# A change to a kernel

A Trainium2 kernel in raw Bass. Each change is traced through the code before it is run; then its result is given, and at the end why.

## The inputs

From the reference program:

~~~python
kernel_name = 'mk_vit_tower_cls_d2_tok_img1024_r4_af2195'
~~~

The reference program's inputs, by name, type and shape:

~~~text
x: float32 [32, 3, 96, 96]
cls_tok: float32 [1, 1, 256]
L0_tok_W: float32 [768, 256]
L0_tok_b: float32 [256]
L0_attn_Wq: float32 [256, 256]
L0_attn_bq: float32 [256]
L0_attn_Wk: float32 [256, 256]
L0_attn_bk: float32 [256]
L0_attn_Wv: float32 [256, 256]
L0_attn_bv: float32 [256]
L0_attn_dist_emb: float32 [511, 16]
L0_attn_Wo: float32 [256, 256]
L0_attn_bo: float32 [256]
L0_attn_ln_gamma: float32 [256]
L0_attn_ln_beta: float32 [256]
L0_ffn_ln1_g: float32 [256]
L0_ffn_ln1_b: float32 [256]
L0_ffn_ln2_g: float32 [256]
L0_ffn_ln2_b: float32 [256]
L0_ffn_Wq: float32 [256, 256]
L0_ffn_bq: float32 [256]
L0_ffn_Wk: float32 [256, 256]
L0_ffn_bk: float32 [256]
L0_ffn_Wv: float32 [256, 256]
L0_ffn_bv: float32 [256]
L0_ffn_Wo: float32 [256, 256]
L0_ffn_bo: float32 [256]
L0_ffn_Wr: float32 [256, 8]
L0_ffn_br: float32 [8]
L0_ffn_e_w1: float32 [8, 256, 1024]
L0_ffn_e_b1: float32 [8, 1024]
L0_ffn_e_w2: float32 [8, 1024, 256]
L0_ffn_e_b2: float32 [8, 256]
L1_attn_Wq: float32 [256, 256]
L1_attn_bq: float32 [256]
L1_attn_Wk: float32 [256, 256]
L1_attn_bk: float32 [256]
L1_attn_Wv: float32 [256, 256]
L1_attn_bv: float32 [256]
L1_attn_Wo: float32 [256, 256]
L1_attn_bo: float32 [256]
L1_attn_m: float32 [16]
L1_ffn_qw: float32 [256, 256]
L1_ffn_qb: float32 [256]
L1_ffn_kw: float32 [256, 64]
L1_ffn_kb: float32 [64]
L1_ffn_vw: float32 [256, 64]
L1_ffn_vb: float32 [64]
L1_ffn_ow: float32 [256, 256]
L1_ffn_ob: float32 [256]
L1_ffn_gate_w: float32 [256, 8]
L1_ffn_w1: float32 [8, 256, 512]
L1_ffn_w2: float32 [8, 512, 256]
L1_ffn_norm1_w: float32 [256]
L1_ffn_norm2_w: float32 [256]
~~~

## The kernel

This version passes the check below. Parts that the changes do not touch are left out, as marked.

~~~python
from contextlib import ExitStack
import numpy as np
import concourse.bass as bass
from concourse import mybir
F32 = mybir.dt.float32
I32, U32 = mybir.dt.int32, mybir.dt.uint32
ALU = mybir.AluOpType
ACT = mybir.ActivationFunctionType
AX = mybir.AxisListType
IMAGES, PER = 32, 3
GROUPS = -(-IMAGES // PER)
PATCH, SIDE = 16, 6
SEQ = SIDE * SIDE + 1
TOK = PER * SEQ
E, HEADS, HD = 256, 16, 16
CT = E // 128
HC = HEADS // CT
PK = 3 * PATCH * PATCH // 128
K0, K1 = (SEQ + 1) // 2, SEQ // 2
HS = SEQ * HEADS
# ... lines 21 to 24 left out
EXPERTS = 8
F0, F1 = 1024, 512
CAPACITY = int(1.25 * IMAGES * SEQ * 2 / EXPERTS)
LAST_REAL = (IMAGES - (GROUPS - 1) * PER) * SEQ
# ... lines 29 to 34 stand in the diff
MASKED = -1e30
ROWS = ["a_bo", "a_g", "a_b", "f_bo", "l_bq", "l_bk", "l_bv", "l_bo", "g_ob", "g_n1", "g_n2"]
COLS = ["a_bq", "a_bk", "a_bv", "f_g1", "f_b1", "f_g2", "f_b2", "f_bq", "f_bk", "f_bv",
# ... lines 38 to 40 left out
def build_tower(nc, A):
    ctx = ExitStack()
    with ctx:
        def sb(name, shape, dtype=F32):
            return ctx.enter_context(nc.sbuf_tensor("sb_" + name, shape, dtype))
        def sem(name):
            return ctx.enter_context(nc.semaphore(name))
        bank = [ctx.enter_context(nc.psum_tensor(f"bank{i}", [128, 512], F32)) for i in range(8)]
        ident = sb("ident", [128, 128])
        head_of_row = sb("head_of_row", [128, HC])
        third_of_head = sb("third_of_head", [TOK, HEADS])
        causal = sb("causal", [TOK, SEQ])
        of_image = sb("of_image", [TOK, PER])
        same_head = sb("same_head", [128, 128])
# ... lines 55 to 67 stand in the diff
        wtok = sb("wtok", [128, PK, E])
        base = sb("base", [TOK, E])
        relq = sb("relq", [128, REL, HC])
        relk = sb("relk", [128, REL, HC])
# ... lines 72 to 79 stand in the diff
        def col(name, c):
# ... lines 81 to 87 stand in the diff
        GATE = sb("GATE", [TOK, GROUPS, EXPERTS])
        slot = sb("slot", [TOK, EXPERTS, GROUPS], U32)
        entry = sb("entry", [TOK, EXPERTS, GROUPS, 2])
        plan_f = sb("plan_f", [1, 2, 3, EXPERTS + 1])
        plan = sb("plan", [1, 2, 3, EXPERTS + 1], I32)
# ... lines 93 to 106 stand in the diff
        SUM_dram = nc.dram_tensor("SUM_dram", [GROUPS * TOK + TILE, E], F32, kind="Internal").ap()
        LIST_dram = [nc.dram_tensor(f"LIST_dram{i}", [EXPERTS * SLOTS[i], 2], F32, kind="Internal").ap()
                     for i in range(2)]
        rel_scratch = {n: nc.dram_tensor("scratch_" + n, [2, TOK, REL * HEADS], F32, kind="Internal").ap()
                       for n in ("q", "k")}
        def of_group(t, g, width=E):
            return t[:, bass.ds(g * width, width)]
        DVE_LINKS = {"rel": 10, "causal": 7, "gqa": 8}
        POOL_LINKS = {"rel": 2, "causal": 2, "gqa": 2}
        def attention(tag, banks, same_buffers=None):
# ... lines 117 to 122 left out
            for n, shape in dict(
                    xin=[TOK, E], h0=[TOK, E], res=[TOK, E], hold=[TOK, E], work=[TOK, E], work2=[TOK, E],
                    xT=[128, CT, TOK], qT=[128, CT, TOK], kT=[128, CT, TOK], qM=[128, CT, PER, TOK],
                    kB=[128, CT, TOK, HC], vB=[TOK, PER, E], sc=[TOK, HS], pr=[TOK, HS],
# ... lines 127 to 131 left out
            for n in ("x3", "xin", "xT_psum", "xT", "qk_psum", "v_psum", "qT", "kT", "qM", "kB", "vB", "s_psum",
                      "shifted", "exped", "probs", "pT_psum", "pT", "c_psum", "cx", "cT_psum", "cT", "o_psum",
                      "stat", "rstd", "stat2", "rstd2", "in2", "bias_in", "done", "dve", "pool"):
                L["s_" + n] = sem(f"{tag}_{n}")
            return L
        a1 = attention("rel", bank[0:4])
# ... lines 138 to 143 stand in the diff
        nT = sb("nT", [128, CT, TOK])
        gT = sb("gT", [128, CT, TOK])
        ln = dict(b=bank[0:4])
        kb_flat = a1["kB"][:].rearrange("p c t h -> p (c t h)")
# ... lines 148 to 154 left out
        for n in ("stat", "rstd", "xin", "xT_psum", "xT", "qkv_psum", "qkv", "squares", "norm2", "norm", "qn",
                  "km", "qT_psum", "qT", "kv_psum", "kv", "cT_psum", "cT", "o_psum", "bias_in", "done", "dve",
                  "pool"):
            ln["s_" + n] = sem("cos_" + n)
        LN_LINKS = 2
        s_const = sem("s_const")
        s_patch = sem("s_patch")
        s_tok = sem("s_tok")
        s_qe_psum = sem("s_qe_psum")
        s_qe = sem("s_qe")
        s_qe_out = [sem(f"s_qe_out{i}") for i in range(2)]
        s_rel_in = sem("s_rel_in")
        s_relsum = sem("s_relsum")
        s_nT_psum = sem("s_nT_psum")
        s_nT = sem("s_nT")
        s_log = sem("s_log")
        s_lg = sem("s_lg")
        s_scale = sem("s_scale")
        s_scale2 = sem("s_scale2")
        s_gT_psum = sem("s_gT_psum")
        s_gT = sem("s_gT")
        s_glog = sem("s_glog")
        s_glg = sem("s_glg")
# ... lines 178 to 184 stand in the diff
        s_tie_listed = sem("s_tie_listed")
# ... lines 186 to 192 stand in the diff
        s_shifted0 = sem("s_shifted0")
        s_y_sum = sem("s_y_sum")
        s_links = sem("s_links")
        RING = 4
# ... lines 197 to 201 left out
        s_fin_stat = sem("s_fin_stat")
        s_fin_rstd = sem("s_fin_rstd")
        s_fin = sem("s_fin")
        s_out = sem("s_out")
        s_fin_pool = sem("s_fin_pool")
        fin = dict(st=sb("fin_st", [TOK, GROUPS, 6]), mv=sb("fin_mv", [TOK, GROUPS, 2]),
                              va=sb("fin_va", [TOK, GROUPS]), rs=sb("fin_rs", [TOK, GROUPS]))
        loads = [(ident, A["c_ident"]), (head_of_row, A["c_head_of_row"]), (third_of_head, A["c_third"]),
# ... lines 210 to 216 stand in the diff
        carriers = [0]
        def idle_element():
            carriers[0] += 1
            return idle[0:1, carriers[0] - 1:carriers[0]]
        def carry_dve():
            nc.vector.memset(idle_element(), 0.0)
        def carry_pool():
# ... lines 224 to 265 stand in the diff
                    .then_inc(s_weights[b], 16)
                eng.dma_start(b_dn[b][:], A["eb2"][bass.ds(e, 1)].rearrange("o n -> (o n)").partition_broadcast(TILE))\
                    .then_inc(s_weights[b], 16)
        @block.sync
        def _(sp):
            for dst, src in loads:
                sp.dma_start(dst[:], src[:]).then_inc(s_const, 16)
            sp.dma_start(rows[:].rearrange("p r e -> p (r e)"),
                         A["rows"].rearrange("r e -> (r e)").partition_broadcast(TOK)).then_inc(s_const, 16)
            sp.dma_start(br0[:], A["br0"].partition_broadcast(TOK)).then_inc(s_const, 16)
            def send_relative(n):
                for i, way in enumerate(("q", "k")):
                    sp.wait_ge(s_qe, 6 * n + 3 * i + 3)
                    dst = rel_scratch[way][0]
                    sp.dma_start(dst, qe[:, i, :]).then_inc(s_qe_out[i], 16)
                for i, way in enumerate(("q", "k")):
                    sp.wait_ge(s_qe_out[i], 16 * (n + 1))
                    src = rel_scratch[way]
                    wide = REL * HEADS
                    for j in range(PER):
# ... lines 286 to 290 left out
                        dst = relb[j * SEQ:(j + 1) * SEQ, i, :]
                        if way == "k":
                            dst = dst.rearrange("p (r h) -> p r h", h=HEADS)
                        sp.dma_start(dst, bass.AP(tensor=src.tensor, offset=at, ap=ap)).then_inc(s_rel_in, 16)
            def relative_block(n, last=False):
                if not last:
                    sp.wait_ge(s_tok, n + 1)
                    at = bass.ds(n + 1, 1)
                    sp.dma_start(patches, A["xT"][at].rearrange("o p k t -> p (o k) t")).then_inc(s_patch, 16)
# ... lines 300 to 305 stand in the diff
            relative_block(GROUPS - 1, last=True)
            def lists(M):
                i_ = M["i"]
                sp.wait_ge(M["s_plan"], 1)
                sp.wait_ge(M["s_listed"], 16 * 2 * GROUPS)
                if M is m0:
                    more = sp.value_load(ties[0:1, 0:1], min_val=0, max_val=EXPERTS * IMAGES * SEQ)
# ... lines 313 to 336 stand in the diff
            def groups_of(t, lo, hi):
                return t[:, lo * E:hi * E].rearrange("t (g e) -> t g e", e=E)
            lists(m0)
# ... lines 340 to 345 stand in the diff
            sp.dma_start(A["out"], H[:]).then_inc(s_out, 16)
            sp.wait_ge(s_out, 16)
        @block.tensor
        def _(pe):
            def transpose_in(L, n):
# ... lines 351 to 354 left out
                last.then_inc(L["s_xT_psum"], 1)
# ... lines 356 to 364 left out
            def project_values(L, n, p):
                pe.wait_ge(L["s_x3"], L["at"] + n + 1)
                for j in range(PER):
                    dst = (L["b"][0][0:TOK, j * E:(j + 1) * E] if j < 2 else L["b"][3][0:TOK, 0:E])
# ... lines 369 to 371 left out
            def scores(L, n):
                pe.wait_ge(L["s_kB"], L["at"] + n + 1)
                pe.wait_ge(L["s_qM"], L["at"] + n + 1)
                for b, (lo, hi) in enumerate(((0, K0), (K0, SEQ))):
                    dst = L["b"][1 + b][0:TOK, 0:(hi - lo) * HEADS].rearrange("p (k h) -> p k h", h=HEADS)
                    for j in range(PER):
                        for c in range(CT):
                            last = nc.tensor.matmul(dst[:, :, c * HC:(c + 1) * HC], L["qM"][:, c, j, :],
                                                    L["kB"][:, c, j * SEQ + lo:j * SEQ + hi, :],
                                                    start=(j == 0 and c == 0), stop=(j == PER - 1 and c == CT - 1),
                                                    skip_group_check=True)
                last.then_inc(L["s_s_psum"], 1)
            def transpose_probs(L, n):
                pe.wait_ge(L["s_probs"], L["at"] + n + 1)
                for t in range(CHUNKS):
                    w = min(HPC * SEQ, HS - t * HPC * SEQ)
                    dst = L["b"][0 if t < 3 else 3][0:w, (t % 3) * TOK:(t % 3 + 1) * TOK]
                    last = nc.tensor.transpose(dst, L["pr"][:, t * HPC * SEQ:t * HPC * SEQ + w], ident[0:TOK, 0:TOK])
                last.then_inc(L["s_pT_psum"], 1)
            def contexts(L, n):
                pe.wait_ge(L["s_pT"], L["at"] + n + 1)
                for j in range(PER):
                    dst = L["b"][1][0:SEQ, j * E:(j + 1) * E] if j < 2 else L["b"][2][0:SEQ, 0:E]
# ... lines 395 to 425 left out
            def distances(n):
                pe.wait_ge(a1["s_qT"], n + 1)
                pe.wait_ge(a1["s_kT"], n + 1)
                for i, (x, table) in enumerate(((a1["qT"], relq), (a1["kT"], relk))):
                    for part in range(3):
# ... lines 431 to 434 left out
                        dst = a1["b"][1 + u % 2][0:TOK, 0:(hi - lo) * HEADS]
                        dst = dst.rearrange("p (r h) -> p r h", h=HEADS)
# ... lines 437 to 502 left out
            def rank(M):
# ... lines 504 to 506 left out
                nc.tensor.matmul(bank[0][0:TOK, 0:n], before[:, :], tmp8[1][:].rearrange(flat), start=True, stop=False)
                nc.tensor.matmul(bank[0][0:TOK, 0:n], ones[:, :], tmp8[2][:].rearrange(flat), start=False, stop=True)
                nc.tensor.matmul(bank[0][0:TOK, n:n + EXPERTS], ones[:, :], tmp8[1][:, GROUPS - 1, :], start=True, stop=False)
                nc.tensor.matmul(bank[0][0:TOK, n:n + EXPERTS], ones[:, :], tmp8[2][:, GROUPS - 1, :], start=False, stop=True)\
                    .then_inc(M["s_rank_psum"], 1)
            def experts(M):
                nf, width = M["nf"], M["width"]
# ... lines 514 to 553 stand in the diff
                if not first:
                    pe.wait_ge(ln["s_done"], n)
                pe.wait_ge(ln["s_xin"], n + 1)
                for c in range(CT):
                    last = nc.tensor.transpose(ln["b"][0][:, c * TOK:(c + 1) * TOK], ln["xin"][:, c * 128:(c + 1) * 128],
                                               ident[0:TOK, 0:TOK])
                last.then_inc(ln["s_xT_psum"], 1)
# ... lines 561 to 639 left out
        def _(act):
            def copy_scaled(L, n, p=None):
                act.wait_ge(L["s_xT_psum"], L["at"] + n + 1)
# ... lines 643 to 646 left out
                for c in range(CT):
                    last = nc.scalar.activation(L["xT"][:, c, :], L["b"][0][:, c * TOK:(c + 1) * TOK], ACT.Identity,
                                                bias=col(p + "_b1", c), scale=col(p + "_g1", c))
                last.then_inc(L["s_xT"], 1)
            def queries_keys(L, n, bq, bk):
                act.wait_ge(L["s_qk_psum"], L["at"] + n + 1)
                for src, dst, bias, s in ((L["b"][1], L["qT"], bq, L["s_qT"]), (L["b"][2], L["kT"], bk, L["s_kT"])):
                    for c in range(CT):
                        last = nc.scalar.activation(dst[:, c, :], src[:, c * TOK:(c + 1) * TOK], ACT.Identity,
                                                    bias=col(bias, c))
# ... lines 657 to 673 left out
            def ctx_T(L, n, bv):
                act.wait_ge(L["s_cT_psum"], L["at"] + n + 1)
                for c in range(CT):
                    last = nc.scalar.activation(L["cT"][:, c, :], L["b"][0][:, c * TOK:(c + 1) * TOK], ACT.Identity,
                                                bias=col(bv, c))
# ... lines 679 to 688 left out
            def normed_T(n, first=False):
                act.wait_ge(s_nT_psum, n + 1)
                for c in range(CT):
                    last = nc.scalar.activation(nT[:, c, :], a2["b"][0][:, c * TOK:(c + 1) * TOK], ACT.Identity,
                                                bias=col("f_b2", c), scale=col("f_g2", c))
                last.then_inc(s_nT, 1)
                act.wait_ge(a2["s_in2"], n + 1)
                act.dma_start(X_dram[bass.ds(n * TOK, TOK)], a2["work2"][:]).then_inc(s_rows, 16)
                act.wait_ge(a2["s_done"], n + 1)
                act.dma_start(SUM_dram[bass.ds(n * TOK, TOK)], of_group(H, n)).then_inc(s_rows, 16)
            act.dma_start(LIST_dram[0], A["c_list0"]).then_inc(s_init, 16)
            act.dma_start(LIST_dram[1], A["c_list1"]).then_inc(s_init, 16)
# ... lines 701 to 733 left out
            nc.scalar.activation(tmp8[1][:], tmp8[0][:], ACT.Exp).then_inc(m0["s_exp"], 1)
            def gelus(M, norm, bias):
# ... lines 736 to 746 stand in the diff
                                                    ACT.Identity if norm else ACT.Copy, **kw)
                    last.then_inc(M["s_x_T"], 1)
                    for f in range(nf):
                        act.wait_ge(M["s_up"], u * nf + f + 1)
# ... lines 751 to 765 stand in the diff
            gelus(m0, True, True)
            nc.scalar.activation(inv_scale[:, 0, :], cols[:, COLS.index("l_m"), :], ACT.Sigmoid)\
                .then_inc(s_scale, 1)
            act.wait_ge(s_scale, 1)
            nc.scalar.activation(inv_scale[:, 1, :], inv_scale[:, 0, :], ACT.Exp, scale=-float(np.log(SEQ)))\
                .then_inc(s_scale2, 1)
            def cos_1(n):
                act.wait_ge(ln["s_xT_psum"], n + 1)
# ... lines 774 to 786 left out
            def src_T(n):
# ... lines 788 to 791 left out
                act.dma_start(X_dram[bass.ds(n * TOK, TOK)], a3["work2"][:]).then_inc(s_rows, 16)
                act.dma_start(SUM_dram[bass.ds(n * TOK, TOK)], a3["work2"][:]).then_inc(s_rows, 16)
# ... lines 794 to 826 left out
            nc.scalar.activation(tmp8[0][:], LOGITS[:], ACT.Sigmoid).then_inc(m1["s_exp"], 1)
            gelus(m1, False, False)
        @block.vector
        def _(dve):
# ... lines 831 to 851 left out
            def causal_pre(n, first=False):
# ... lines 853 to 858 left out
                normed(a2["res"][:], of_group(H, n), a2["mv"][:, 0:1], a2["rs"][:, 0:1]).then_inc(a2["s_xin"], 1)
            def keys(L, n):
                dve.wait_ge(L["s_kT"], L["at"] + n + 1)
                k = L["kT"][:].rearrange("p c t -> p (c t)")
                nc.vector.tensor_tensor(
                    L["kB"][:].rearrange("p c t h -> p (c t) h"), k[:, :, None].to_broadcast([128, CT * TOK, HC]),
                    head_of_row[:, None, :].to_broadcast([128, CT * TOK, HC]), ALU.mult).then_inc(L["s_kB"], 1)
# ... lines 866 to 874 left out
            def shift(L, n, extra):
                dve.wait_ge(L["s_s_psum"], L["at"] + n + 1)
                for b, (lo, hi) in enumerate(((0, K0), (K0, SEQ))):
                    s = L["b"][1 + b][0:TOK, 0:(hi - lo) * HEADS].rearrange("p (k h) -> p k h", h=HEADS)
                    o = L["sc"][:, lo * HEADS:hi * HEADS].rearrange("p (k h) -> p k h", h=HEADS)
                    if extra == "rel":
                        ins = nc.vector.tensor_tensor(o, s, relb[:, 0, lo * HEADS:hi * HEADS]
                                                      .rearrange("p (k h) -> p k h", h=HEADS), ALU.add)
                    elif extra == "causal":
                        ins = nc.vector.tensor_tensor(o, s, causal[:, lo:hi, None].to_broadcast(
# ... lines 885 to 924 left out
            def logits_in(n, s_in, s_done_, src, bias):
                dve.wait_ge(s_in, n + 1)
                dst = LOGITS[:].rearrange("p g e -> p (g e)")[:, bass.ds(n * EXPERTS, EXPERTS)]
# ... lines 928 to 941 left out
            def gqa_post(n):
# ... lines 943 to 952 left out
                nc.vector.scalar_tensor_tensor(a3["work2"][:], a3["work"][:], a3["rs2"][:, 0:1], row("g_n1"),
                                               ALU.mult, ALU.mult).then_inc(a3["s_in2"], 1)
# ... lines 955 to 1010 left out
            dve.wait_ge(m0["s_exp"], 1)
# ... lines 1012 to 1023 left out
            def route(M):
                i_ = M["i"]
                def lk(ins):
                    mlink(ins)
                lk(nc.vector.tensor_scalar(chosen[:, GROUPS - 1, :], chosen[:, GROUPS - 1, :], real[:, 0:1], None, ALU.mult))
                lk(nc.vector.memset(prefix[:, 0, :], 0.0))
                for g in range(1, GROUPS):
                    ins = nc.vector.tensor_tensor(prefix[:, g, :], prefix[:, g - 1, :], chosen[:, g - 1, :], ALU.add)
# ... lines 1032 to 1047 left out
                for k in range(2):
                    ins = entries(lk, k)
                    if k == 0:
                        lk(ins)
                ins.then_inc(M["s_entries"], 1)
                whole = M["tiles"] - 1
                count = bank[0][0:1, n:n + EXPERTS]
                tiles, at, last = (plan_f[0:1, i_, j, :] for j in range(3))
# ... lines 1056 to 1063 stand in the diff
                lk(nc.vector.memset(at[:, 0:1], 0.0))
                if M is m0:
                    lk(nc.vector.tensor_reduce(ties_f[:], count, AX.X, ALU.add))
                    lk(nc.vector.tensor_scalar(ties[:], ties_f[:], -2.0 * IMAGES * SEQ, None, ALU.add))
                for e in range(EXPERTS):
                    lk(nc.vector.tensor_tensor(at[:, e + 1:e + 2], at[:, e:e + 1], tiles[:, e:e + 1], ALU.add))
                nc.vector.tensor_copy(plan[0:1, i_, :, :], plan_f[0:1, i_, :, :]).then_inc(M["s_plan"], 1)
                dve.wait_ge(M["s_plan"], 1)
                if M is m0:
# ... lines 1073 to 1078 left out
                    with dve.If(more > 0):
                        for k in range(2, EXPERTS):
                            ins = entries(tie_link, k)
                            if k < EXPERTS - 1:
                                tie_link(ins)
                        ins.then_inc(s_tie_entries, 1)
# ... lines 1085 to 1108 stand in the diff
            dve.wait_ge(s_back[1], 16)
            def cos_pre(n):
                nc.vector.bn_stats(ln["st"][:], of_group(H, n)).then_inc(ln["s_dve"], 1)
                dve.wait_ge(ln["s_dve"], n * LN_LINKS + 1)
                carry_dve()
                nc.vector.bn_aggr(ln["mv"][:], ln["st"][:]).then_inc(ln["s_stat"], 1)
                dve.wait_ge(ln["s_rstd"], n + 1)
                normed(ln["xin"][:], of_group(H, n), ln["mv"][:, 0:1], ln["rs"][:, 0:1]).then_inc(ln["s_xin"], 1)
# ... lines 1117 to 1144 left out
            def cos_post(n):
                dve.wait_ge(ln["s_o_psum"], n + 1)
                dve.wait_ge(ln["s_bias_in"], n + 1)
                nc.vector.tensor_tensor(of_group(H, n), ln["b"][0][0:TOK, 0:E], ln["hold"][:], ALU.add).then_inc(ln["s_done"], 1)
# ... lines 1149 to 1174 left out
            dve.sem_inc(s_glg, 1)
# ... lines 1176 to 1188 left out
            dve.wait_ge(m1["s_exp"], 1)
# ... lines 1190 to 1226 left out
        def _(pool):
# ... lines 1228 to 1256 left out
                    last = nc.gpsimd.tensor_copy(L["qM"][:, :, j, j * SEQ:(j + 1) * SEQ],
                                                 L["qT"][:, :, j * SEQ:(j + 1) * SEQ])
# ... lines 1259 to 1280 left out
            def add_rows(M):
                i_ = M["i"]
# ... lines 1283 to 1289 left out
                def wait_alone():
                    pool.sem_inc(s_idle, 1)
                pool.wait_ge(m0["s_added"], 16)
                pool.wait_ge(m1["s_added"], 16)
# ... lines 1294 to 1297 left out
                if M is m0:
                    more = pool.value_load(ties[0:1, 0:1], min_val=0, max_val=EXPERTS * IMAGES * SEQ)
                    with pool.If(more > 0):
                        pool.wait_ge(s_tie_entries, 1)
                        for k in range(2, EXPERTS):
                            list_tokens(k, s_tie_listed)
# ... lines 1304 to 1327 stand in the diff
            for i, value in enumerate((EPS, EPS_A, EPS_R)):
                nc.gpsimd.memset(eps[:, i:i + 1], value)
            nc.gpsimd.memset(ones[:], 1.0)
            nc.gpsimd.memset(a2["qM"][:], 0.0)
            nc.gpsimd.memset(a1["qM"][:], 0.0).then_inc(s_zeroed, 1)
# ... lines 1333 to 1374 left out
            def cos_bias(n, first=False):
                if not first:
                    pool.wait_ge(ln["s_done"], n)
                nc.gpsimd.tensor_tensor(ln["hold"][:], of_group(H, n), row("l_bo"), ALU.add).then_inc(ln["s_bias_in"], 1)
# ... lines 1379 to 1427 left out
def _layout(i):
# ... lines 1429 to 1435 left out
    base = np.empty((PER, SEQ, E), f)
# ... lines 1437 to 1439 left out
    a["wtok"] = _by_tile(i["L0_tok_W"])
# ... lines 1441 to 1459 left out
    last = emb.shape[0] // 2
# ... lines 1461 to 1473 left out
    p, t = np.arange(128), np.arange(TOK)
    a["c_ident"] = np.eye(128, dtype=f)
    a["c_head_of_row"] = (p[:, None] // HD == np.arange(HC)).astype(f)
    a["c_third"] = (t[:, None] // SEQ == np.arange(HEADS) % HPC).astype(f)
    a["c_causal"] = np.where(np.arange(SEQ) > t[:, None] % SEQ, f(MASKED), f(0))
    a["c_of_image"] = (t[:, None] // SEQ == np.arange(PER)).astype(f)
# ... lines 1480 to 1487 stand in the diff
    entry[..., 0] = t[:, None, None] + TOK * np.arange(GROUPS)
    a["c_entry"] = entry.view(f)
    for k, n in enumerate(SLOTS):
        empty = np.zeros((EXPERTS * n, 2), np.int32)
        empty[:, 0] = GROUPS * TOK + np.arange(EXPERTS * n) % TILE
# ... lines 1493 to 1496 left out
def kernel(**inputs):
# ... lines 1498 to 1501 left out
    A = {n: nc.dram_tensor("in_" + n, v.shape, mybir.dt.from_np(v.dtype), kind="ExternalInput").ap()
         for n, v in arrays.items()}
    A["out"] = nc.dram_tensor("out", (TOK, GROUPS * E), F32, kind="ExternalOutput").ap()
# ... lines 1505 to 1508 left out
~~~

## The check

Each version is built for the chip and then run in the instruction-level simulator with its race detector on. The run must end, and the outputs must be finite and agree with the reference within bounds. A version can fail by a data race, a semaphore race, a deadlock, NaN or inf, wrong values, a read of memory that it has not written, or a refusal by the build. The simulator fills memory that was never written with NaN and refuses most reads of bytes that still belong to an earlier tile.

## Change 1, to the kernel above

~~~diff
--- before.py
+++ after.py
@@ -29,6 +29,7 @@
 TILE = 128
 TILES = (-(-IMAGES * SEQ // TILE), -(-CAPACITY // TILE))
 AHEAD = 4
+BUFS = 3
 SLOTS = tuple(n * TILE for n in TILES)
 FAR = 2 ** 20
 EPS, EPS_A, EPS_R = 1e-5, 1e-12, 1e-6
@@ -55,13 +56,12 @@
         before = sb("before", [TOK, TOK])
         ones = sb("ones", [TOK, TOK])
         half = sb("half", [TOK, 1])
-        idle = sb("idle", [1, 128])
+        idle = sb("idle", [1, 160])
         eps = sb("eps", [TOK, 3])
         rev8 = sb("rev8", [TOK, EXPERTS])
         slot_base = sb("slot_base", [TOK, 2, EXPERTS])
         real = sb("real", [TOK, 1])
         fulls = sb("fulls", [1, TILES[0] - 1])
-        row_step = sb("row_step", [1, 2, EXPERTS])
         rows = sb("rows", [TOK, len(ROWS), E])
         cols = sb("cols", [128, len(COLS), CT])
         mats = sb("mats", [128, len(MATS), CT, E])
@@ -72,8 +72,8 @@
         wr0 = sb("wr0", [128, CT, EXPERTS])
         wr1 = sb("wr1", [128, CT, EXPERTS])
         br0 = sb("br0", [TOK, EXPERTS])
-        b_up = [sb(f"b_up{i}", [128, F0 // 128]) for i in range(2)]
-        b_dn = [sb(f"b_dn{i}", [TILE, E]) for i in range(2)]
+        b_up = [sb(f"b_up{i}", [128, F0 // 128]) for i in range(BUFS)]
+        b_dn = [sb(f"b_dn{i}", [TILE, E]) for i in range(BUFS)]
         inv_scale = sb("inv_scale", [128, 2, CT])
         def row(name):
             return rows[:, ROWS.index(name), :]
@@ -81,7 +81,8 @@
             return cols[:, COLS.index(name), c:c + 1]
         def mat(name, c, lo=0, hi=E):
             return mats[:, MATS.index(name), c, lo:hi]
-        H = sb("H", [TOK, GROUPS * E])
+        H_all = sb("H", [128, GROUPS * E])
+        H = H_all[0:TOK, :]
         SRC_all = sb("SRC", [128, GROUPS * E])
         SRC = SRC_all[0:TOK, :]
         LOGITS = sb("LOGITS", [TOK, GROUPS, EXPERTS])
@@ -93,14 +94,12 @@
         ties_f = sb("ties_f", [1, 1])
         ties = sb("ties", [1, 1], I32)
         over = sb("over", [1, EXPERTS, TILES[0] - 1])
-        in_list = sb("in_list", [TILE, 2])
-        out_list = sb("out_list", [TILE, 2])
-        x_rows = sb("x_rows", [TILE, E])
+        lists_in = [sb(f"list{i}", [TILE, TILES[0], 2]) for i in range(BUFS)]
+        out_row = sb("out_row", [TILE, 1])
         x_T = sb("x_T", [128, CT, TILE])
-        y_sum = sb("y_sum", [TILE, E])
-        y_rows = sb("y_rows", [TILE, E])
         w_up = [sb(f"w_up{i}", [128, CT * F0]) for i in range(2)]
         w_dn = [sb(f"w_dn{i}", [128, F0 // 128 * E]) for i in range(2)]
+        up3, dn3 = (H_all, SRC_all[:, F1 * CT:]), (SRC_all, SRC_all)
         mid_flat = sb("mid", [128, 2 * REL * HEADS + 2 * HS])
         mid = mid_flat[:, 0:F0 // 128 * TILE].rearrange("p (f t) -> p f t", t=TILE)
         X_dram = nc.dram_tensor("X_dram", [GROUPS * TOK + TILE, E], F32, kind="Internal").ap()
@@ -138,6 +137,10 @@
         a2 = attention("causal", bank[4:8])
         a3 = attention("gqa", bank[4:8], same_buffers=a2)
         s_zeroed = sem("s_zeroed")
+        rows_flat = a1["kB"][:].rearrange("p c t h -> p (c t h)")
+        x_rows = [[rows_flat[:, (2 * i + j) * E:(2 * i + j + 1) * E] for j in range(2)] for i in range(BUFS)]
+        y_flat = a1["qM"][:].rearrange("p c j t -> p (c j t)")
+        y_sum, y_rows = y_flat[:, 0:E], y_flat[:, E:2 * E]
         patches = SRC_all[:, 0:PK * TOK].rearrange("p (k t) -> p k t", t=TOK)
         qe = mid_flat[0:TOK, 0:2 * REL * HEADS].rearrange("p (i r) -> p i r", i=2)
         relb = mid_flat[0:TOK, 2 * REL * HEADS:2 * REL * HEADS + 2 * HS].rearrange("p (i r) -> p i r", i=2)
@@ -178,7 +181,8 @@
         s_rows = sem("s_rows")
         s_idle = sem("s_idle")
         s_init = sem("s_init")
-        s_weights = [sem(f"s_weights{i}") for i in range(2)]
+        s_list = [sem(f"s_list{i}") for i in range(BUFS)]
+        s_weights = [sem(f"s_weights{i}") for i in range(BUFS)]
         s_back = [sem(f"s_back{i}") for i in range(2)]
         s_tie_links = sem("s_tie_links")
         s_tie_entries = sem("s_tie_entries")
@@ -186,7 +190,7 @@
         def mixture(i, width):
             M = dict(i=i, tag=f"moe{i}", width=width, nf=width // 128, tiles=TILES[i], slots=SLOTS[i])
             for n in ("exp", "chosen", "rank_psum", "plan", "entries", "listed", "up", "act",
-                      "in_list", "x_rows", "xT_psum", "x_T", "down", "out_list", "y", "added"):
+                      "x_rows", "xT_psum", "x_T", "down", "y", "added"):
                 M["s_" + n] = sem(f"moe{i}_{n}")
             return M
         m0, m1 = mixture(0, F0), mixture(1, F1)
@@ -210,7 +214,7 @@
                  (causal, A["c_causal"]), (of_image, A["c_of_image"]), (same_head, A["c_same_head"]),
                  (before, A["c_before"]), (rev8, A["c_rev8"]),
                  (slot_base, A["c_slot_base"]), (real, A["c_real"]), (fulls, A["c_fulls"]),
-                 (row_step, A["c_row_step"]), (entry, A["c_entry"]), (base, A["base"]), (wtok, A["wtok"]),
+                 (entry, A["c_entry"]), (base, A["base"]), (wtok, A["wtok"]),
                  (cols, A["cols"]), (relq, A["relq"]), (relk, A["relk"]), (wr0, A["wr0"]), (wr1, A["wr1"]),
                  (mats, A["mats"])]
         N_LOADS = len(loads) + 2
@@ -224,42 +228,64 @@
             nc.gpsimd.tensor_tensor(idle_element(), half[0:1, :], half[0:1, :], ALU.add)
         def carry_pe(free):
             nc.tensor.matmul(free[0:1, 0:1], ident[:, 0:1], ident[:, 0:1], start=True, stop=True)
-        def walk(eng, M, tile, expert=None):
+        def walk(eng, M, tile, unroll=False):
             i_ = M["i"]
-            with eng.Fori(0, EXPERTS // 2) as i:
-                for b in range(2):
-                    e = 2 * i + b
-                    n = eng.value_load(plan[0:1, i_, 0, bass.ds(e, 1)], min_val=1, max_val=M["tiles"])
-                    at = eng.value_load(plan[0:1, i_, 1, bass.ds(e, 1)], min_val=0, max_val=M["tiles"] * EXPERTS)
-                    if expert:
-                        expert(i, b, e, at)
-                    tile(i, b, e, 0, at)
-                    for t in range(1, min(AHEAD, M["tiles"])):
-                        with eng.If(n > t):
-                            tile(i, b, e, t, at + t)
-                    if M["tiles"] > AHEAD:
-                        with eng.If(n > AHEAD):
-                            with eng.Fori(AHEAD, M["tiles"]) as t:
+            def expert(i, b):
+                e = BUFS * i + b
+                if b > 1:
+                    e = nc.s_assert_within(e, 0, EXPERTS - 1)
+                n = eng.value_load(plan[0:1, i_, 0, bass.ds(e, 1)], min_val=1, max_val=M["tiles"])
+                at = eng.value_load(plan[0:1, i_, 1, bass.ds(e, 1)], min_val=0, max_val=M["tiles"] * EXPERTS)
+                tile(i, b, e, 0, 0, at)
+                for t in range(1, min(AHEAD, M["tiles"])):
+                    with eng.If(n > t):
+                        tile(i, b, e, t, t % 2, at + t)
+                if M["tiles"] > AHEAD:
+                    with eng.If(n > AHEAD):
+                        if unroll:
+                            for t in range(AHEAD, M["tiles"]):
                                 with eng.If(n > t):
-                                    tile(i, b, e, t, at + t)
+                                    tile(i, b, e, t, t % 2, at + t)
+                        else:
+                            with eng.Fori(AHEAD, M["tiles"], 2) as t:
+                                for k in range(2):
+                                    with eng.If(n > t + k):
+                                        tile(i, b, e, t + k, k, at + (t + k))
                                 eng.nop()
-                            eng.nop()
+                        eng.nop()
+            with eng.Fori(0, -(-EXPERTS // BUFS)) as i:
+                for b in range(BUFS):
+                    if b < EXPERTS % BUFS:
+                        expert(i, b)
+                    else:
+                        with eng.If(i < EXPERTS // BUFS):
+                            expert(i, b)
+                eng.nop()
+        def is_first(t):
+            return isinstance(t, int) and t == 0
         def tiles_so_far(eng, M):
             return eng.value_load(plan[0:1, M["i"], 1, EXPERTS:EXPERTS + 1], min_val=EXPERTS,
                                   max_val=M["tiles"] * EXPERTS)
         def after_first(eng, i, b, t, what):
-            if b == 0 and isinstance(t, int) and t == 0:
+            if b == 0 and is_first(t):
                 with eng.If(i > 0):
                     what()
             else:
                 what()
         block = ctx.enter_context(nc.Block())
         LOADS = (4, 2)
-        def weights_there(M, i):
-            return 16 * (LOADS[0] * (i + 1) if M is m0 else LOADS[0] * EXPERTS // 2 + LOADS[1] * (i + 1))
+        def weights_there(M, i, b):
+            before_ = 0 if M is m0 else LOADS[0] * len(range(b, EXPERTS, BUFS))
+            return 16 * (before_ + LOADS[M["i"]] * (i + 1))
+        def list_there(M, i, b):
+            return 16 * ((0 if M is m0 else len(range(b, EXPERTS, BUFS))) + i + 1)
+        def up_of(M, b):
+            return w_up[b] if b < 2 else up3[M["i"]]
+        def down_of(M, b):
+            return w_dn[b] if b < 2 else dn3[M["i"]]
         def load_expert(eng, M, e, b):
             up, down = (A["e_w1"], A["e_w2"]) if M is m0 else (A["g_w1"], A["g_w2"])
-            for dst, src in ((w_up[b][:, 0:CT * M["width"]], up), (w_dn[b][:, 0:M["nf"] * E], down)):
+            for dst, src in ((up_of(M, b)[:, 0:CT * M["width"]], up), (down_of(M, b)[:, 0:M["nf"] * E], down)):
                 eng.dma_start(dst, src[bass.ds(e, 1)].rearrange("o p n -> p (o n)")).then_inc(s_weights[b], 16)
             if M is m0:
                 eng.dma_start(b_up[b][:], A["eb1"][bass.ds(e, 1)].rearrange("o p n -> p (o n)"))\
@@ -300,6 +326,7 @@
                 send_relative(n)
             sp.dma_start(patches, A["xT"][0]).then_inc(s_patch, 16)
             load_expert(sp, m0, 0, 0)
+            load_expert(sp, m0, 1, 1)
             relative_block(0)
             with sp.Fori(1, GROUPS - 1) as n:
                 relative_block(n)
@@ -313,24 +340,18 @@
                     with sp.If(more > 0):
                         sp.wait_ge(s_tie_listed, 16 * (EXPERTS - 2) * GROUPS)
                     sp.nop()
-                def out_of(u, slot_):
-                    sp.wait_ge(M["s_added"], 16 * u)
-                    sp.dma_start(out_list[:], LIST_dram[i_][bass.ds(slot_, TILE)]).then_inc(M["s_out_list"], 16)
-                def tile(i, b, e, t, u):
-                    sp.wait_ge(M["s_xT_psum"], u + 1)
-                    sp.dma_start(in_list[:], LIST_dram[i_][bass.ds(e * M["slots"] + t * TILE, TILE)])\
-                        .then_inc(M["s_in_list"], 16)
-                    def before_it():
-                        if isinstance(t, int) and t == 0:
-                            out_of(u, sp.value_load(plan[0:1, i_, 2, bass.ds(e, 1)], min_val=0,
-                                                    max_val=EXPERTS * M["slots"] - TILE))
-                        else:
-                            out_of(u, e * M["slots"] + (t - 1) * TILE)
-                    after_first(sp, i, b, t, before_it)
+                def tile(i, b, e, t, parity, u):
+                    if is_first(t):
+                        with sp.If(i > 0):
+                            at = sp.value_load(plan[0:1, i_, 1, bass.ds(nc.s_assert_within(e - 2, 1, EXPERTS - 1), 1)],
+                                               min_val=0, max_val=M["tiles"] * EXPERTS)
+                            sp.wait_ge(M["s_added"], 16 * (at + 1))
+                            sp.sem_inc(s_idle, 1)
+                        sp.dma_start(lists_in[b][:, 0:M["tiles"], :],
+                                     LIST_dram[i_][bass.ds(e * M["slots"], M["slots"])]
+                                     .rearrange("(t p) w -> p t w", p=TILE)).then_inc(s_list[b], 16)
                 walk(sp, M, tile)
                 u = tiles_so_far(sp, M)
-                out_of(u, sp.value_load(plan[0:1, i_, 2, EXPERTS:EXPERTS + 1], min_val=0,
-                                        max_val=EXPERTS * M["slots"] - TILE))
                 sp.wait_ge(M["s_added"], 16 * (u + 1))
             def sum_rows(lo, hi):
                 return SUM_dram[lo * TOK:hi * TOK].rearrange("(g t) e -> t g e", t=TOK)
@@ -340,6 +361,7 @@
             sp.dma_start(groups_of(H, 0, 1), sum_rows(0, 1)).then_inc(s_back[0], 16)
             sp.dma_start(groups_of(H, 1, GROUPS), sum_rows(1, GROUPS)).then_inc(s_back[1], 16)
             load_expert(sp, m1, 0, 0)
+            load_expert(sp, m1, 1, 1)
             lists(m1)
             sp.dma_start(groups_of(SRC, 0, GROUPS), sum_rows(0, GROUPS)).then_inc(s_back[0], 16)
             sp.wait_ge(s_fin, GROUPS)
@@ -514,40 +536,39 @@
                 pe.wait_ge(M["s_plan"], 1)
                 def down(u, f, b):
                     pe.wait_ge(M["s_act"], RING + u * nf + f + 1)
-                    return nc.tensor.matmul(bank[5][:, 0:E], mid[:, f, :], w_dn[b][:, f * E:(f + 1) * E],
+                    return nc.tensor.matmul(bank[5][:, 0:E], mid[:, f, :], down_of(M, b)[:, f * E:(f + 1) * E],
                                             start=(f == 0), stop=(f == nf - 1))
                 def tail(u, b):
                     down(u, nf - 2, b)
                     down(u, nf - 1, b).then_inc(M["s_down"], 1)
-                def tile(i, b, e, t, u):
+                def tile(i, b, e, t, parity, u):
                     pe.wait_ge(M["s_x_rows"], 16 * (u + 1))
                     carry_pe(bank[4])
                     pe.wait_ge(M["s_x_T"], u + 1)
                     carry_pe(bank[4])
                     for c in range(CT):
-                        last = nc.tensor.transpose(bank[4][:, c * TILE:(c + 1) * TILE], x_rows[:, c * 128:(c + 1) * 128],
-                                                   ident[:, :])
+                        last = nc.tensor.transpose(bank[4][:, c * TILE:(c + 1) * TILE],
+                                                   x_rows[b][parity][:, c * 128:(c + 1) * 128], ident[:, :])
                     last.then_inc(M["s_xT_psum"], 1)
-                    start = isinstance(t, int) and t == 0
-                    after_first(pe, i, b, t, lambda: tail(u - 1, 1 - b if start else b))
-                    if start:
-                        pe.wait_ge(s_weights[b], weights_there(M, i))
+                    after_first(pe, i, b, t, lambda: tail(u - 1, (b - 1) % BUFS if is_first(t) else b))
+                    if is_first(t):
+                        pe.wait_ge(s_weights[b], weights_there(M, i, b))
                     pe.wait_ge(M["s_x_T"], u + 2)
                     for f in range(nf):
                         pe.wait_ge(M["s_act"], RING + u * nf + f - 3)
                         for c in range(CT):
                             at = c * width + f * 128
-                            last = nc.tensor.matmul(bank[f % RING][:, 0:TILE], w_up[b][:, at:at + 128], x_T[:, c, :],
+                            last = nc.tensor.matmul(bank[f % RING][:, 0:TILE], up_of(M, b)[:, at:at + 128], x_T[:, c, :],
                                                     start=(c == 0), stop=(c == CT - 1))
                         last.then_inc(M["s_up"], 1)
                         if f == 2:
                             pe.wait_ge(M["s_y"], u + 1)
                         if f >= 2:
                             down(u, f - 2, b)
-                pe.sem_inc(M["s_xT_psum"], 1)
+                pe.sem_inc(M["s_xT_psum"], 2)
                 pe.sem_inc(M["s_down"], 1)
                 walk(pe, M, tile)
-                tail(tiles_so_far(pe, M) - 1, 1)
+                tail(tiles_so_far(pe, M) - 1, (EXPERTS - 1) % BUFS)
             rank(m0)
             experts(m0)
             def cos_block_1(n, first=False):
@@ -736,11 +757,10 @@
                 nf = M["nf"]
                 act.sem_inc(M["s_act"], RING)
                 act.wait_ge(M["s_plan"], 1)
-                def tile(i, b, e, t, u):
-                    start = isinstance(t, int) and t == 0
-                    if start and bias:
-                        act.wait_ge(s_weights[b], weights_there(M, i))
-                    act.wait_ge(M["s_xT_psum"], u + 2)
+                def tile(i, b, e, t, parity, u):
+                    if is_first(t) and bias:
+                        act.wait_ge(s_weights[b], weights_there(M, i, b))
+                    act.wait_ge(M["s_xT_psum"], u + 3)
                     for c in range(CT):
                         kw = dict(bias=col("f_b2", c), scale=col("f_g2", c)) if norm else {}
                         last = nc.scalar.activation(x_T[:, c, :], bank[4][:, c * TILE:(c + 1) * TILE],
@@ -751,15 +771,15 @@
                         kw = dict(bias=b_up[b][:, f:f + 1]) if bias else {}
                         nc.scalar.activation(mid[:, f, :], bank[f % RING][:, 0:TILE], ACT.Gelu, **kw)\
                             .then_inc(M["s_act"], 1)
-                        if f == 2 and start:
+                        if f == 2 and is_first(t):
                             def load_next():
                                 act.wait_ge(M["s_down"], u + 1)
                                 act.wait_ge(M["s_y"], u + 1)
-                                load_expert(act, M, nc.s_assert_within(e + 1, 1, EXPERTS - 1), 1 - b)
-                            if b == 0:
+                                load_expert(act, M, nc.s_assert_within(e + 2, 2, EXPERTS - 1), (b + 2) % BUFS)
+                            if b == BUFS - 1:
                                 load_next()
                             else:
-                                with act.If(i < EXPERTS // 2 - 1):
+                                with act.If(i < EXPERTS // BUFS):
                                     load_next()
                 act.sem_inc(M["s_x_T"], 1)
                 walk(act, M, tile)
@@ -1056,8 +1076,7 @@
                 lk(nc.vector.tensor_tensor(over[:, :, 0:whole], count[:, :, None].to_broadcast([1, EXPERTS, whole]),
                                            fulls[:, None, 0:whole].to_broadcast([1, EXPERTS, whole]), ALU.is_gt))
                 lk(nc.vector.tensor_reduce(tiles[:, 0:EXPERTS], over[:, :, 0:whole], AX.X, ALU.add))
-                lk(nc.vector.scalar_tensor_tensor(last[:, 1:EXPERTS + 1], tiles[:, 0:EXPERTS], float(TILE),
-                                                  row_step[:, i_, :], ALU.mult, ALU.add))
+                lk(nc.vector.tensor_copy(last[:, 1:EXPERTS + 1], tiles[:, 0:EXPERTS]))
                 lk(nc.vector.tensor_scalar(tiles[:, 0:EXPERTS], tiles[:, 0:EXPERTS], 1.0, None, ALU.add))
                 lk(nc.vector.memset(tiles[:, EXPERTS:EXPERTS + 1], 0.0))
                 lk(nc.vector.memset(last[:, 0:1], 0.0))
@@ -1085,24 +1104,36 @@
                         dve.wait_ge(s_tie_entries, 1)
                     dve.nop()
             def weigh(M, bias):
-                def out_of(u, b):
+                def out_of(u, b, t):
                     dve.wait_ge(M["s_down"], u + 1)
-                    dve.wait_ge(M["s_out_list"], 16 * u)
+                    carry_dve()
+                    dve.wait_ge(M["s_added"], 16 * u)
+                    carry_dve()
+                    entry_ = lists_in[b][:].rearrange("p t w -> p (t w)")
+                    nc.vector.tensor_copy(out_row[:].bitcast(U32), entry_[:, bass.ds(t * 2, 1)].bitcast(U32))
                     src = bank[5][:, 0:E]
                     if bias:
                         nc.vector.tensor_tensor(y_sum[:], src, b_dn[b][:], ALU.add).then_inc(s_y_sum, 1)
                         dve.wait_ge(s_y_sum, u)
                         src = y_sum[:]
-                    nc.vector.tensor_scalar(y_rows[:], src, out_list[:, 1:2], None, ALU.mult).then_inc(M["s_y"], 1)
-                def tile(i, b, e, t, u):
-                    start = isinstance(t, int) and t == 0
-                    after_first(dve, i, b, t, lambda: out_of(u, 1 - b if start else b))
-                    if start and bias:
-                        dve.wait_ge(s_weights[b], weights_there(M, i))
+                    nc.vector.tensor_scalar(y_rows[:], src, entry_[:, bass.ds(t * 2 + 1, 1)], None, ALU.mult)\
+                        .then_inc(M["s_y"], 1)
+                def last_of(e):
+                    return dve.value_load(plan[0:1, M["i"], 2, e:e + 1] if isinstance(e, int) else
+                                          plan[0:1, M["i"], 2, bass.ds(e, 1)], min_val=0, max_val=M["tiles"] - 1)
+                def tile(i, b, e, t, parity, u):
+                    if is_first(t):
+                        after_first(dve, i, b, t, lambda: out_of(u, (b - 1) % BUFS, last_of(e)))
+                        dve.wait_ge(s_list[b], list_there(M, i, b))
                         carry_dve()
+                        if bias:
+                            dve.wait_ge(s_weights[b], weights_there(M, i, b))
+                            carry_dve()
+                    else:
+                        out_of(u, b, t - 1)
                 dve.sem_inc(M["s_y"], 1)
                 walk(dve, M, tile)
-                out_of(tiles_so_far(dve, M), 1)
+                out_of(tiles_so_far(dve, M), (EXPERTS - 1) % BUFS, last_of(EXPERTS))
             route(m0)
             weigh(m0, True)
             dve.wait_ge(s_back[0], 16)
@@ -1304,24 +1335,35 @@
                     pool.nop()
                 pool.wait_ge(s_rows, 32 * GROUPS * (i_ + 1))
                 def out_of(u):
-                    pool.wait_ge(M["s_y"], u + 1)
+                    pool.wait_ge(M["s_y"], u)
                     wait_alone()
                     pool.indirect_dma_start(
-                        out=SUM_dram, out_offset=bass.IndirectOffsetOnAxis(ap=out_list[:, 0:1].bitcast(U32), axis=0),
+                        out=SUM_dram, out_offset=bass.IndirectOffsetOnAxis(ap=out_row[:, 0:1].bitcast(U32), axis=0),
                         in_=y_rows[:], in_offset=None, compute_op=ALU.add, bounds_check=GROUPS * TOK + TILE - 1,
                         oob_is_err=True).then_inc(M["s_added"], 16)
-                def tile(i, b, e, t, u):
-                    pool.wait_ge(M["s_in_list"], 16 * (u + 1))
-                    wait_alone()
+                def tile(i, b, e, t, parity, u):
+                    if is_first(t):
+                        pool.wait_ge(s_list[b], list_there(M, i, b))
+                        wait_alone()
                     pool.wait_ge(M["s_xT_psum"], u + 1)
                     wait_alone()
+                    def before_it():
+                        pool.wait_ge(M["s_x_rows"], 16 * u)
+                        wait_alone()
+                    after_first(pool, i, b, t, before_it)
                     pool.indirect_dma_start(
-                        out=x_rows[:], out_offset=None, in_=X_dram,
-                        in_offset=bass.IndirectOffsetOnAxis(ap=in_list[:, 0:1].bitcast(U32), axis=0))\
+                        out=x_rows[b][parity][:], out_offset=None, in_=X_dram,
+                        in_offset=bass.IndirectOffsetOnAxis(ap=lists_in[b][:, t, 0:1].bitcast(U32), axis=0))\
                         .then_inc(M["s_x_rows"], 16)
-                    after_first(pool, i, b, t, lambda: out_of(u))
-                walk(pool, M, tile)
-                out_of(tiles_so_far(pool, M))
+                    if t < 2 and b < 2:
+                        with pool.If(u > 1):
+                            out_of(u)
+                    else:
+                        out_of(u)
+                walk(pool, M, tile, unroll=True)
+                u = tiles_so_far(pool, M)
+                out_of(u)
+                out_of(u + 1)
             pool.dma_start(X_dram[GROUPS * TOK:], A["c_spare"]).then_inc(m0["s_added"], 16)
             pool.dma_start(SUM_dram[GROUPS * TOK:], A["c_spare"]).then_inc(m1["s_added"], 16)
             nc.gpsimd.memset(half[:], -0.5)
@@ -1480,8 +1522,8 @@
     a["c_same_head"] = (p[:, None] // HD == p // HD).astype(f)
     a["c_before"] = (t[:, None] < t).astype(f)
     expert = np.arange(EXPERTS)
-    a["c_row_step"] = np.stack([expert * n for n in SLOTS]).astype(f)[None]
-    a["c_slot_base"] = np.broadcast_to(a["c_row_step"] - f(FAR), (TOK, 2, EXPERTS))
+    first_slot = np.stack([expert * n for n in SLOTS]).astype(f)
+    a["c_slot_base"] = np.broadcast_to(first_slot - f(FAR), (TOK, 2, EXPERTS))
     a["c_real"] = (t[:, None] < LAST_REAL).astype(f)
     a["c_fulls"] = (np.arange(1, TILES[0]) * TILE).astype(f)[None]
     entry = np.zeros((TOK, EXPERTS, GROUPS, 2), np.int32)
~~~

### Trace

1. Hunks in order:
   - BUFS=3; idle grows to 160 columns; row_step is removed; b_up and b_dn become three buffers.
   - H becomes the first 111 rows of H_all. in_list and out_list give way to lists_in[3] and out_row. A third weight set is laid over H_all and SRC_all.
   - x_rows moves into a1["kB"], y_sum and y_rows into a1["qM"].
   - s_list[3] and s_weights[3] are added; s_in_list and s_out_list go.
   - walk runs three experts per trip, with two-tile inner loops.
   - sp preloads expert 1 and loads a whole list per expert.
   - The PE starts s_xT_psum at 2. Act loads expert e+2.
   - The third plan row becomes the last tile index.
   - dve copies the scatter index. Pool scatters two tiles late.

2. Sizes. TOK=111, GROUPS=11, TILES=(10,3). kB holds 2·111·8=1776 floats and x_rows needs 6·256=1536. qM holds 2·3·111=666 and y needs 512. H_all has 2816 columns; m0's up weights take 2048 and its down weights take 2048 of SRC_all. For m1, down takes SRC columns 0 to 1023 and up takes 1024 to 2047, so they are disjoint. Removed row buffers of 3 KiB outweigh the additions. Semaphores: four added, four removed.

3. Does the walk cover eight experts? Trips i=0,1,2. b=0,1 give 0,1,3,4,6,7. b=2 sits under `If(i < 2)` and gives 2,5. The inner trips t=4,6,8 with k=0,1 reach 9. Every expert and tile is visited once.

4. Plan row 2. `tensor_copy(last[:, 1:EXPERTS + 1], tiles[...])` runs before 1 is added, so entry e holds the last tile index of expert e-1, at most 9 or 2. `last_of(e)` bounds it by tiles-1. `last_of(EXPERTS)` gives expert 7, buffer (8-1)%3=1, which matches 7=3·2+1. The link count is unchanged, one for one.

5. Weights. sp loads 0 and 1. At the first tile of e, act loads e+2 into (b+2)%3, the buffer of e-1. Its waits `s_down >= u+1` and `s_y >= u+1` (each starts at 1) mean tile u-1 is multiplied and its bias read; act itself has finished b_up. Loads: i=0 gives 2,3,4; i=1 gives 5,6,7; i=2 none. Thresholds for m1 start from 4·(3,3,2) increments plus 2(i+1), matching the experts per buffer.

6. May the first third-buffer load overwrite live H? At u=0 the two waits pass on the initial increments. But act has already waited for s_up of tile 0. The PE raised that after s_x_rows, and pool issued that gather only after `s_rows >= 32 * GROUPS * (i_ + 1)`. The DMA of H to SUM_dram is therefore complete. H returns from SUM_dram after `s_added >= 16*(u+1)`. For m1, H is untouched and SRC is refilled after the same wait. Earlier readers of SRC lie partly in omitted lines, but the s_rows of the last group follows that group's attention.

7. x_rows. Gather u waits for s_xT_psum ≥ u+1; with the start of 2, tiles through u-2 are transposed. Buffer [b][parity] was last used at t-2 or by an earlier expert, so reuse is ordered. `s_x_rows >= 16*u` keeps one gather in flight; it is skipped only at u=0. Act waits u+3 = 2+(u+1), its own tile.

8. Scatter lag. s_y starts at 1, so pool's `s_y >= u` means tiles through u-2 are written, and out_of(u) scatters tile u-2. The guard `t < 2 and b < 2` with `If(u > 1)` covers u=0 and 1; elsewhere u ≥ 2 because every expert has a tile. After N tiles, out_of(N) and out_of(N+1) scatter N-2 and N-1. With the initial 16, s_added ends at 16(N+1), as sp waits.

9. dve reuse of out_row and y_rows. dve's out_of(u) writes tile u-1 after `s_added >= 16*u`, which counts scatters through u-2. Pool gives that scatter in its tile u, before which it needs only the gather and s_y of u-2. Run at u=2: dve waits 32; pool gathers 2 (transpose 0 done), sees s_y ≥ 2 from tile 0, scatters 0, giving 32. No cycle. At the end dve waits 16N and pool's out_of(N) supplies it.

10. Does s_y cover the index copy? The increment is on the later tensor_scalar; the Trainium skill's page on PSUM states that the VectorE queue is strict FIFO. The y_sum wait uses u, exactly the number of adds. Indices are at most about 1350, far below the 2^24 limit of the fp32 datapath, so the U32 copy is exact.

11. List reuse. sp for e waits 16·(at+1), at being the start of e-2; that is every tile through e-3, the former owner of buffer b. The scatter of tile at-1 happens at pool's tile at+1, which belongs to e-2 or e-1, whose lists are already loaded. No deadlock. The readers, pool's gather and dve's index copy and scalar, precede that scatter.

12. idle. New dve carriers: m0 has 18 tile bodies plus the final, 19·2+6=44; m1 has 9+1, 20+3=23. The total is 67 against 2 before, so 65 extra while idle grows by 32. Does it overflow? Most of the other calls stand in omitted lines; a fault would need more than 93 of them, which the printed lines do not show.

13. Builder concerns. sp's `If(n > t)` now has an empty body, and dve reads a scalar at a register offset. Pool's gather index stays static through unroll=True. No printed line forbids either form.

14. Aliases. y_sum destroys the zeros in a1["qM"], but a3 shares a2's buffers and a1 is finished. ln's views of kB work between the mixtures. Whether w_up[1] is borrowed earlier is not shown; its declaration is its own tensor.

15. Weighing: counters, buffers and handshakes close. The riskiest new access is the third weight set over H_all, closed by pool's s_rows wait through s_x_rows and s_up. What remains is the idle count and build acceptance. The forecast is a pass.

Verdict before the run: it passes the check (chance of passing: 77 in 100).

### Result

The version passed the check.

## Why change 1 passed

A near version failed with a semaphore race:

~~~text
SemaphoreRace: DVE (I-6386) waits for semaphore $224 moe0_list >= 16, which can be met by SP (I-232) (incremented it to 16) and also by SP (I-334) (incremented it to 32): on hardware the wait may pass after either.
~~~

From that version to this one:

~~~diff
--- before.py
+++ after.py
@@ -182,4 +182,5 @@
         s_idle = sem("s_idle")
         s_init = sem("s_init")
+        s_list = [sem(f"s_list{i}") for i in range(BUFS)]
         s_weights = [sem(f"s_weights{i}") for i in range(BUFS)]
         s_back = [sem(f"s_back{i}") for i in range(2)]
@@ -190,5 +191,5 @@
             M = dict(i=i, tag=f"moe{i}", width=width, nf=width // 128, tiles=TILES[i], slots=SLOTS[i])
             for n in ("exp", "chosen", "rank_psum", "plan", "entries", "listed", "up", "act",
-                      "list", "x_rows", "xT_psum", "x_T", "down", "y", "added"):
+                      "x_rows", "xT_psum", "x_T", "down", "y", "added"):
                 M["s_" + n] = sem(f"moe{i}_{n}")
             return M
@@ -277,4 +278,6 @@
             before_ = 0 if M is m0 else LOADS[0] * len(range(b, EXPERTS, BUFS))
             return 16 * (before_ + LOADS[M["i"]] * (i + 1))
+        def list_there(M, i, b):
+            return 16 * ((0 if M is m0 else len(range(b, EXPERTS, BUFS))) + i + 1)
         def up_of(M, b):
             return w_up[b] if b < 2 else up3[M["i"]]
@@ -347,5 +350,5 @@
                         sp.dma_start(lists_in[b][:, 0:M["tiles"], :],
                                      LIST_dram[i_][bass.ds(e * M["slots"], M["slots"])]
-                                     .rearrange("(t p) w -> p t w", p=TILE)).then_inc(M["s_list"], 16)
+                                     .rearrange("(t p) w -> p t w", p=TILE)).then_inc(s_list[b], 16)
                 walk(sp, M, tile)
                 u = tiles_so_far(sp, M)
@@ -1122,5 +1125,5 @@
                     if is_first(t):
                         after_first(dve, i, b, t, lambda: out_of(u, (b - 1) % BUFS, last_of(e)))
-                        dve.wait_ge(M["s_list"], 16 * (BUFS * i + b + 1))
+                        dve.wait_ge(s_list[b], list_there(M, i, b))
                         carry_dve()
                         if bias:
@@ -1341,8 +1344,12 @@
                 def tile(i, b, e, t, parity, u):
                     if is_first(t):
-                        pool.wait_ge(M["s_list"], 16 * (BUFS * i + b + 1))
+                        pool.wait_ge(s_list[b], list_there(M, i, b))
                         wait_alone()
                     pool.wait_ge(M["s_xT_psum"], u + 1)
                     wait_alone()
+                    def before_it():
+                        pool.wait_ge(M["s_x_rows"], 16 * u)
+                        wait_alone()
+                    after_first(pool, i, b, t, before_it)
                     pool.indirect_dma_start(
                         out=x_rows[b][parity][:], out_offset=None, in_=X_dram,
~~~

The easiest place to break is the list prefetch. In trip `i = 0`, `sp.If(i > 0)` skips the s_added wait, so SP issues the lists of experts 0, 1 and 2 with no wait between them.

The near version counted all of them on one semaphore. Its DVE wait `M["s_list"], 16 * (BUFS * i + b + 1)` asked for 16. The message says that SP I-232 (to 16) and SP I-334 (to 32) can both meet it. Those are likely two consecutive list loads. The rule behind the message is that a load's increment which a wait for other loads did not count must be ordered after the wait or after the increments that the wait counted; two loads in flight together give neither order. The Trainium skill's DMA page gives the chip reason: engines finish independently, so two loads in flight can mix their increments on one semaphore. It asks for one semaphore per in-flight slot.

Here `.then_inc(s_list[b], 16)` and `list_there(M, i, b)` do that. Buffer b is loaded again only after `sp.wait_ge(M["s_added"], 16 * (at + 1))`, which means that every tile through expert e-3 has been scattered. DVE and Pool have by then passed their waits for the former list in b. Mixture 1 starts after SP's final s_added wait of mixture 0.

The added `pool.wait_ge(M["s_x_rows"], 16 * u)` likewise leaves one gather in flight; the near run's message does not name it. Chip behaviour: not run.

The trace in hindsight. The forecast was right. Step 11 decided it: the former owner of buffer b is expert e-3, and its readers finish before SP's s_added wait passes. It argued this for the list bytes and did not ask which increments could meet the s_list wait, the near version's fault; the same order answers that too. Step 7 did note for s_x_rows that one gather stays in flight. Step 15 put the greatest risk on the weight overlay instead.

Steps 12, 13 and 14 rested on left-out lines or builder behaviour. The result settles that the build accepts the empty `If` bodies, the register-offset scalar and the 160 idle columns, and that the aliases raise no error in the simulator.

To carry over. When a change issues several DMA loads ahead, check that each buffer in flight that is waited for separately has its own semaphore and that its next load is ordered behind the wait for the former one or behind the former load's completion; a correct partial count on a shared semaphore is not enough while the loads are unordered.
